# A change to a kernel

A Trainium2 kernel in raw Bass. Each change is traced through the code before it is run; then its result is given, and at the end why.

## The inputs

From the reference program:

~~~python
kernel_name = 'mk_metaformer_d2_conv_nhwc256_r4_8f92ba'
~~~

The reference program's inputs, by name, type and shape:

~~~text
x: float32 [4, 16, 16, 64]
L0_conv_Wq: float32 [64, 64]
L0_conv_Wk: float32 [64, 64]
L0_conv_Wv: float32 [64, 64]
L0_conv_w_lr: float32 [64]
L0_conv_w_forget: float32 [64]
L0_conv_w_eta: float32 [64]
L0_conv_w1_0: float32 [64, 128]
L0_conv_w2_0: float32 [128, 64]
L0_conv_w1_1: float32 [64, 128]
L0_conv_w2_1: float32 [128, 64]
L0_ffn_Wr: float32 [64, 8]
L0_ffn_br: float32 [8]
L0_ffn_ln_g: float32 [8, 64]
L0_ffn_ln_b: float32 [8, 64]
L0_ffn_W1: float32 [8, 64, 256]
L0_ffn_b1: float32 [8, 256]
L0_ffn_W2: float32 [8, 256, 64]
L0_ffn_b2: float32 [8, 64]
L1_conv_w1: float32 [1, 1, 64, 16]
L1_conv_b1: float32 [1, 1, 1, 16]
L1_conv_w2: float32 [3, 3, 64, 16]
L1_conv_b2: float32 [1, 1, 1, 16]
L1_conv_w3: float32 [1, 1, 64, 1]
L1_conv_b3: float32 [1, 1, 1, 1]
L1_ffn_U_i: float32 [64, 64]
L1_ffn_V_i: float32 [64, 64]
L1_ffn_b_i: float32 [64]
L1_ffn_U_f: float32 [64, 64]
L1_ffn_V_f: float32 [64, 64]
L1_ffn_b_f: float32 [64]
L1_ffn_U_c: float32 [64, 64]
L1_ffn_V_c: float32 [64, 64]
L1_ffn_b_c: float32 [64]
L1_ffn_U_o: float32 [64, 64]
L1_ffn_V_o: float32 [64, 64]
L1_ffn_b_o: float32 [64]
~~~

## The kernel

This version passes the check below. Parts that the changes do not touch are left out, as marked.

~~~python
from contextlib import ExitStack
import concourse.bass as bass
from concourse import mybir
import numpy as np
F32 = mybir.dt.float32
ALU = mybir.AluOpType
ACT = mybir.ActivationFunctionType
AX = mybir.AxisListType.X
B, T, C, D = 4, 16, 16, 64
DE = 128
NTOK = B * T * C
NT = NTOK // 128
E, H, HC = 8, 256, 2
W = 16
S = W * W
PADW = W + 2
KAPPA = 0.044715
RT2PI = float(np.sqrt(2.0 / np.pi))
CH = 16
FILL, FILL_N = 3, 512
LEAD = 6
AFTER = (8, 14, 10, 4, 0, 20, 4, 28)
BUSY = (10, 4, 4, 2, 2, 0, 5, 5, 4, 0, 4, 2)
MEM_UN = 4
TP = T + MEM_UN
def wide(ap, n):
    return bass.AP(ap.tensor, ap.offset, [*ap.ap, [0, n]])
def mid(ap, n):
    return bass.AP(ap.tensor, ap.offset, [ap.ap[0], [0, n], *ap.ap[1:]])
def build(nc, i_, out):
    with ExitStack() as ctx:
        def sb(name, shape):
            return ctx.enter_context(nc.sbuf_tensor(name, shape, F32))
        names = {}
        def sem(name):
            if name not in names:
                names[name] = ctx.enter_context(nc.semaphore(name))
            return names[name]
        bk = ctx.enter_context(nc.psum_tensor("bk", [128, 8, 512], F32))
        ident = sb("ident", [128, 128])
        wqkv = sb("wqkv", [128, 3 * D])
        wgate = sb("wgate", [128, 3])
        gaff = sb("gaff", [3, 2])
        gsel = sb("gsel", [3, 3, 128])
        memw = sb("memw", [128, 2 * DE])
        wr = sb("wr", [128, E])
        br = sb("br", [128, E])
        lng = sb("lng", [D, E])
        lnb = sb("lnb", [D + 1, E])
        w1 = sb("w1", [D + 1, E, H])
        w1g = sb("w1g", [128, E, H])
        w2 = sb("w2", [128, E, HC, D])
        b2 = sb("b2", [E, D])
        c1p = sb("c1p", [D + 1, 4, D + 1])
        c1last = sb("c1last", [D + 1, D + 1])
        cw = sb("cw", [128, 6, 9, 128])
        cb2 = sb("cb2", [128, 1])
        w3 = sb("w3", [128, D])
        b3 = sb("b3", [128, 1])
        lu = sb("lu", [D + 1, 3, D])
        lv = sb("lv", [D, 3, D])
        notfirst = sb("notfirst", [128, NT * E])
        xs = sb("xs", [128, NT, D])
        xc = sb("xc", [128, NT, D])
        bst = sb("bst", [128, NT, 6])
        mv = sb("mv", [128, NT, 2])
        xn = sb("xn", [128, NT, D])
        st = sb("st", [128, NT])
        rs = sb("rs", [128, NT])
        sd = sb("sd", [128, NT])
        nt = sb("nt", [128, 2 * NT])
        qkv2 = sb("qkv2", [128, NT, 2])
        xnT = sb("xnT", [128, NTOK])
        gS = sb("gS", [3, NTOK])
        gsum = sb("gsum", [3, B * T])
        glin = sb("glin", [3, B * T])
        gates = sb("gates", [128, 3, B, TP])
        lrtok = sb("lrtok", [128, TP])
        qksq = sb("qksq", [128, NT, 2 * D])
        qkr = sb("qkr", [128, NT, 2])
        KK = sb("KK", [128, NT, 2 * D])
        QV = sb("QV", [128, NT, 2 * D])
# ... lines 83 to 90 left out
        def part(base, n, k):
            return mem[:, base:base + n * k].rearrange("p (n k) -> p n k", n=n)
        WB = B * 2 * DE
        P = part(0, B, 2 * DE)
        M = part(WB, B, 2 * DE)
        Me = part(2 * WB, B, 2 * DE)
        Pf = part(3 * WB, B, 2 * DE)
        Q = part(4 * WB, B, 2 * DE)
# ... lines 99 to 119 left out
        FW = sb("FW", [128, 2 * DE])
# ... lines 121 to 123 left out
        XT = KK
        x2A = sb("x2A", [128, NTOK])
        t1T = sb("t1T", [128, NTOK])
        L = sb("L", [128, NT, E])
# ... lines 128 to 140 left out
        yT = [sb(f"yT{n}", [128, NTOK // 2]) for n in range(2)]
        fold = sb("fold", [128, D])
        pick3 = sb("pick3", [128, E])
        halves = QV[:, :, :].rearrange("p n c -> p (n c)")
        W3 = halves[:, 0:NTOK // 2].bitcast(mybir.dt.bfloat16)
        sel = halves[:, NTOK // 2:NTOK].bitcast(mybir.dt.bfloat16)
        rest = KK[:, :, :].rearrange("p n c -> p (n c)")
        c1a = sb("c1a", [D + 1, D + 1])
        c1b = sb("c1b", [D + 1, D + 1])
        xcT = x2A[0:D + 1]
        img = [sb(f"img{n}", [128, PADW, PADW]) for n in range(2)]
        zim = [sb(f"zim{n}", [128, PADW, PADW]) for n in range(2)]
        rz = [sb(f"rz{n}", [128, S]) for n in range(2)]
        sc0 = sb("sc0", [128, NT, D + 1])
        b3n = sb("b3n", [128, 1])
        A3 = part(3 * WB - NT * D, NT, D)
        scanned = part(3 * WB, NT, D + 1)
        prod = part(4 * WB, NT, D + 1)
        t3T = part(0, S, B)[0:D + 1]
        hist = part(S * B, S + 1, B)[0:D + 1]
        lvh = sb("lvh", [D + 1, 3, D])
        gp = sb("gp", [D, B, 3])
        og = sb("og", [D, B])
        cs = bk[0:D, 4, 0:6 * B].rearrange("p (n b k) -> p n b k", n=2, b=B)
        warm = sb("warm", [1, 2])
        idle = ctx.enter_context(nc.sbuf_tensor("idle", [128, 128 + FILL_N], mybir.dt.bfloat16))
        def inner(t):
            return t[:, 1:1 + W, 1:1 + W]
        block = ctx.enter_context(nc.Block())
        @block.sync
        def _(sp):
            sp.dma_start(xs[:, :, :], i_["x"]).then_inc(sem("ld_x"), 16)
            for dst, key, s in ((ident[:, :], "ident", "ld_id"), (wqkv[:, :], "wqkv", "ld_a"), (wgate[:, :], "wgate", "ld_a"),
                                (gaff[:, :], "gaff", "ld_g"), (gsel[:, :, :], "gsel", "ld_g"), (memw[:, :], "memw", "ld_m"),
                                (lng[:, :], "lng", "ld_w1"), (lnb[:, :], "lnb", "ld_w1"), (w1[:, :, :], "w1", "ld_w1"),
                                (w2[:, :, :, :], "w2", "ld_w2"), (b2[:, :], "b2", "ld_w2"),
                                (wr[D:128, :], "wr", "ld_r"), (br[:, :], "br", "ld_r"), (notfirst[:, :], "notfirst", "ld_r"),
                                (c1p[:, :, :], "c1p", "ld_c1"), (c1last[:, :], "c1last", "ld_c1"),
                                (w3[:, :], "w3", "ld_3"), (b3[:, :], "b3", "ld_3"), (cb2[:, :], "cb2", "ld_3"),
                                (lu[:, :, :], "lu", "ld_l"), (lv[:, :, :], "lv", "ld_l"),
                                (cw[:, :, :, :], "cw", "ld_cw")):
                sp.dma_start(dst, i_[key]).then_inc(sem(s), 16)
            sp.wait_ge(sem("x_done"), 1)
            sp.dma_start(out, xs[:, :, :]).then_inc(sem("stored"), 16)
            sp.wait_ge(sem("stored"), 16)
        @block.gpsimd
        def _(pool):
            nc.gpsimd.memset(idle[:, :], 0.0)
            nc.gpsimd.memset(xnT[:, :], 0.0).then_inc(sem("idle"), 1)
            for t in (*kcur, h1T, dT, dh1T):
                nc.gpsimd.memset(t[:, :, :], 0.0)
            nc.gpsimd.memset(M[:, :, :], 0.0)
            nc.gpsimd.memset(gates[:, :, :, :], 0.0)
            nc.gpsimd.memset(lrtok[:, :], 0.0)
            nc.gpsimd.memset(kk[:, :, S:], 0.0)
            nc.gpsimd.memset(vT[:, :, S:], 0.0)
            nc.gpsimd.memset(sc0[:, :, :], 0.0)
            nc.gpsimd.memset(gp[:, :, :], 0.0)
            for t in (*img, *zim):
                nc.gpsimd.memset(t[:, :, :], 0.0)
            nc.gpsimd.memset(qq[:, :], 0.0)
            nc.gpsimd.memset(warm[:, :], 0.0).then_inc(sem("cleared"), 1)
            def prefetch(t, n):
                nc.gpsimd.tensor_copy(kcur[n][:, :, 0:C], kview(kk, t))
                nc.gpsimd.tensor_copy(vcur[n][:, :, :], kview(vT, t))
                nc.gpsimd.tensor_copy(gcur[n][:, :, :], gates[:, :, :, bass.ds(t, 1)].rearrange("p g b o -> p g (b o)"))
                nc.gpsimd.tensor_copy(lrcur[n][:, :], lrtok[:, bass.ds(t, 1)]).then_inc(sem("pre"), 1)
            def kview(tile, t, lo=0):
                return tile[lo:128, :, bass.ds(t * C, C)]
            pool.wait_ge(sem("cleared"), 1)
            pool.wait_ge(sem("gates"), 5)
            pool.wait_ge(sem("kkT_a"), 2)
            pool.wait_ge(sem("kkT_v"), 2)
            prefetch(0, 0)
            with nc.gpsimd.Fori(0, T, MEM_UN) as i:
                for u in range(MEM_UN):
                    t = i + u
                    n = u % 2
                    pool.wait_ge(sem("pre"), t + 1)
                    pool.wait_ge(sem("m_new"), t + 1)
                    nc.gpsimd.tensor_tensor(Me[:, :, :], M[:, :, :], wide(gcur[n][:, 0, :], 2 * DE), ALU.mult)
                    nc.gpsimd.tensor_tensor(Pf[:, :, :], P[:, :, :], wide(gcur[n][:, 1, :], 2 * DE),
                                            ALU.mult).then_inc(sem("decayed"), 1)
                    pool.wait_ge(sem("decayed"), t + 1)
                    nc.gpsimd.tensor_tensor(Q[:, :, :], Pf[:, :, :], Me[:, :, :], ALU.add).then_inc(sem("Q"), 1)
                    prefetch(t + 1, 1 - n)
            pool.wait_ge(sem("pre"), T + 1)
            nc.gpsimd.memset(h1F[0:D, :], 0.0).then_inc(sem("h1F_zeros"), 1)
            nc.gpsimd.memset(w1g[:, :, :], 0.0)
            nc.gpsimd.memset(x2A[:, :], 0.0).then_inc(sem("zeros"), 1)
            pool.wait_ge(sem("zeros"), 1)
            pool.wait_ge(sem("ld_w1"), 48)
            nc.gpsimd.tensor_tensor(w1g[0:D, :, :], w1[0:D, :, :], wide(lng[:, :], H), ALU.mult).then_inc(sem("w1g"), 1)
            pool.wait_ge(sem("f_y"), 2)
            pool.wait_ge(sem("w1g"), 1)
            nc.gpsimd.memset(W3, 0.0).then_inc(sem("zeros3"), 1)
            nc.gpsimd.memset(hist[:, :, :], 0.0).then_inc(sem("h_zeros"), 1)
        @block.tensor
        def _(pe):
            up = ident[64:128, 64:128]
            def busy(count, bank):
                for _ in range(count):
                    nc.tensor.matmul(bk[:, bank, 0:512], idle[:, 0:128], idle[:, 128:128 + 512], start=True, stop=True)
            def keep_busy(place, bank):
                for _ in range(BUSY[place]):
                    nc.tensor.matmul(bk[:, bank, 0:256], idle[:, 0:128], idle[:, 128:128 + 256], start=True, stop=True)
            pe.wait_ge(sem("idle"), 1)
            busy(AFTER[2], 7)
            pe.wait_ge(sem("ld_id"), 16)
# ... lines 250 to 347 left out
                    def grad21(b):
                        r = slice(32 * b, 32 * b + C)
                        nc.tensor.matmul(bk[:, 4 + b, 192:256], g1tok[r, :], dtok[r, :], start=True, stop=True)
# ... lines 351 to 400 left out
            for n in range(NT):
                if n % 4 == 0:
                    pe.wait_ge(sem("f_g1"), n // 4 + 1)
                nc.tensor.matmul(bk[:, n // 4, (n % 4) * D:(n % 4 + 1) * D], g1F[:, n * 128:(n + 1) * 128], FW[:, DE + D:2 * DE],
                                 start=True, stop=False)
                ins = nc.tensor.matmul(bk[:, n // 4, (n % 4) * D:(n % 4 + 1) * D], h1F[:, n * 128:(n + 1) * 128], ident[:, 64:128],
                                       start=False, stop=True)
                if n % 4 == 3:
                    ins.then_inc(sem("f_y"), 1)
# ... lines 410 to 435 left out
            def up_proj(g):
                for c in range(HC):
                    k = g * HC + c
                    if k >= 4:
                        pe.wait_ge(sem("hT"), k - 3)
                    nc.tensor.matmul(bk[:, 4 + k % 4, :], w1g[:, g % E, c * 128:(c + 1) * 128],
                                     x2A[:, g // E * 512:(g // E + 1) * 512], start=True, stop=True).then_inc(sem("hid_ps"), 1)
            def spread(g):
                if g >= 2:
                    pe.wait_ge(sem("hw"), g - 1)
                nc.tensor.matmul(bk[:, g % 2, :], sel[:, g % E * 128:(g % E + 1) * 128], W3[:, g // E * 512:(g // E + 1) * 512],
                                 start=True, stop=True).then_inc(sem("spread"), 1)
            def down_proj(g):
                hf, e = g // E, g % E
                if e == 0:
                    nc.tensor.matmul(bk[0:D, 2 + hf, :], b2[:, :], W8T[:, hf * 512:(hf + 1) * 512], start=True, stop=False,
                                     skip_group_check=True)
                pe.wait_ge(sem("hw"), g + 1)
                for c in range(HC):
                    ins = nc.tensor.matmul(bk[c * D:(c + 1) * D, 2 + hf, :], w2[:, e, c, :], hT[:, e, c, :],
                                           start=(e == 0 and c == 1), stop=(e == E - 1), skip_group_check=True)
                ins.then_inc(sem("down"), 1)
            def back(hf):
                pe.wait_ge(sem("yT"), hf + 1)
                for j in range(4):
                    ins = nc.tensor.matmul(bk[:, 2 + hf, j * D:(j + 1) * D], yT[hf][:, j * 128:(j + 1) * 128], fold[:, :],
                                           start=True, stop=True)
                ins.then_inc(sem("back"), 1)
# ... lines 464 to 493 left out
            for g in range(2):
# ... lines 495 to 497 left out
                ins.then_inc(sem("c1out"), 1)
            def taps(bank, kind, src, first, last):
                for k in range(9):
                    ins = nc.tensor.matmul(bk[:, bank, 0:S], cw[:, kind, k, :], src[:, k // 3:k // 3 + W, k % 3:k % 3 + W],
                                           start=(first and k == 0), stop=(last and k == 8), skip_group_check=True)
                return ins
            busy(AFTER[6], 0)
            pe.wait_ge(sem("ld_cw"), 16)
            pe.wait_ge(sem("img"), 2)
            taps(0, 0, img[0], True, False)
            taps(0, 1, img[1], False, True).then_inc(sem("z_ps"), 1)
            taps(1, 3, img[1], True, False)
            pe.wait_ge(sem("z"), 1)
            taps(0, 2, zim[0], False, True).then_inc(sem("z_ps"), 1)
            pe.wait_ge(sem("z"), 2)
            taps(1, 4, zim[0], False, True).then_inc(sem("z_ps"), 1)
            pe.wait_ge(sem("z"), 3)
            taps(1, 5, zim[1], False, True).then_inc(sem("z_ps"), 1)
            for g in range(2):
                pe.wait_ge(sem("rz"), g + 1)
                for c in range(2):
                    ins = nc.tensor.transpose(bk[:, 2 + g, c * 128:(c + 1) * 128], rz[g][:, c * 128:(c + 1) * 128], ident[:, :])
                ins.then_inc(sem("A3_ps"), 1)
            busy(AFTER[7], 0)
            pe.wait_ge(sem("ln"), 3)
            for n in range(NT):
                ins = nc.tensor.transpose(bk[0:D, 4 + n // 4, (n % 4) * 128:(n % 4 + 1) * 128], xn[:, n, :], ident[:, :])
                if n % 4 == 3:
                    ins.then_inc(sem("t3T_ps"), 1)
            pe.wait_ge(sem("ld_l"), 32)
            pe.wait_ge(sem("t3T"), 3)
            gate_at = ((0, 0), (0, D), (1, 0))
            def inputs_part(chunk, g):
                k, row = gate_at[g]
                nc.tensor.matmul(bk[row:row + D, 2 * (chunk % 2) + k, 0:CH * B], lu[:, g, :], t3T[:, chunk * CH:(chunk + 1) * CH, :],
                                 start=True, stop=False, skip_group_check=True)
            def recurrent(s, g):
                k, row = gate_at[g]
                c = s % CH * B
                return nc.tensor.matmul(bk[row:row + D, 2 * (s // CH % 2) + k, c:c + B], lvh[:, g, :], hist[:, s, :],
                                        start=False, stop=True, skip_group_check=True)
            for g in range(3):
                inputs_part(0, g)
            pe.wait_ge(sem("h_zeros"), 1)
            for s in range(S):
                pe.wait_ge(sem("h_new"), s + 1)
                recurrent(s, 0)
                recurrent(s, 1).then_inc(sem("gates_ig"), 1)
                recurrent(s, 2).then_inc(sem("gate_o"), 1)
                fills = FILL
                if 2 <= s % CH < 5 and s // CH + 1 < S // CH:
                    inputs_part(s // CH + 1, s % CH - 2)
                    fills = max(fills - 1, 0)
                for _ in range(fills if s + 1 < S else 0):
                    nc.tensor.matmul(bk[0:D, 5, 0:FILL_N], idle[:, 0:D], idle[:, 128:128 + FILL_N], start=True, stop=True)
            pe.wait_ge(sem("h_new"), S + 1)
            for n in range(NT):
                b, c = n // 2, n % 2
                ins = nc.tensor.transpose(bk[:, 7, n * D:(n + 1) * D], hist[0:D, 1 + c * 128:1 + (c + 1) * 128, b], ident[0:D, 0:D])
            ins.then_inc(sem("hs_ps"), 1)
        @block.scalar
        def _(act):
            def table(f):
                nc.scalar.activation(warm[:, 0:1], warm[:, 1:2], f)
            def root(n):
                act.wait_ge(sem("var"), n)
                nc.scalar.activation(sd[:, :], rs[:, :], ACT.Sqrt).then_inc(sem("std"), 1)
            act.wait_ge(sem("cleared"), 1)
            table(ACT.Sqrt)
            root(1)
            for n in range(2):
                act.wait_ge(sem("xnT_ps"), n + 1)
                nc.scalar.copy(xnT[0:D, n * 512:(n + 1) * 512], bk[0:D, n, :]).then_inc(sem("xnT"), 1)
            act.wait_ge(sem("qkv_ps"), 4)
            qkv = bk[:, 4:8, 0:384].rearrange("p k (n c) -> p k n c", n=2)
# ... lines 573 to 578 left out
            for n in range(2):
                act.wait_ge(sem("glog"), n + 1)
                nc.scalar.activation(gS[:, n * 512:(n + 1) * 512], bk[0:3, 2 + n, :], ACT.Tanh, scale=0.5).then_inc(sem("gS"), 1)
            act.wait_ge(sem("kkT_ps"), 1)
            nc.scalar.copy(kk[:, 0:2, 0:S], bk[:, 0, :].rearrange("p (b s) -> p b s", b=2)).then_inc(sem("kkT_a"), 1)
# ... lines 584 to 586 left out
            def tokens(t):
                return t.rearrange("p (b c) -> p b c", b=B)[:, :, 0:C]
            with nc.scalar.Fori(0, T, MEM_UN) as i:
                for u in range(MEM_UN):
# ... lines 591 to 595 left out
                    act.wait_ge(sem("ktok_ps"), t1)
                    nc.scalar.activation(ktok[:, :], bk[:, 2, 448:448 + D], ACT.Copy, scale=lr).then_inc(sem("ktok"), 1)
                    act.wait_ge(sem("g0T_ps"), t1)
                    nc.scalar.copy(g0T[:, :, :], tokens(bk[:, 0, 0:128])).then_inc(sem("g0T"), 1)
                    act.wait_ge(sem("w11T_ps"), t1)
                    nc.scalar.copy(w11T[:, :, :].rearrange("p b e -> p (b e)"), bk[:, 3, 256:512]).then_inc(sem("w11T"), 1)
                    act.wait_ge(sem("a0u"), t1)
                    nc.scalar.activation(a0t[:, :], a0u[:, :], ACT.Tanh, scale=RT2PI * KAPPA).then_inc(sem("a0t"), 1)
                    act.wait_ge(sem("a0t"), t1)
                    nc.scalar.activation(a0s[:, :], a0t[:, :], ACT.Square).then_inc(sem("a0tq"), 1)
# ... lines 606 to 612 left out
                    act.wait_ge(sem("h1tok_ps"), t1)
                    nc.scalar.activation(h1tok[:, :], bk[:, 0, 128:128 + D], ACT.Copy, scale=lr).then_inc(sem("h1tok"), 1)
                    act.wait_ge(sem("a1u"), t1)
                    nc.scalar.activation(a1t[:, :], a1u[:, :], ACT.Tanh, scale=RT2PI * KAPPA).then_inc(sem("a1t"), 1)
                    act.wait_ge(sem("a1t"), t1)
                    nc.scalar.activation(a1s[:, :], a1t[:, :], ACT.Square).then_inc(sem("a1tq"), 1)
                    act.wait_ge(sem("w20T_ps"), t1)
                    nc.scalar.mul(w20T[64:128, :, :].rearrange("p b e -> p (b e)"), bk[0:D, 6, :], 0.5).then_inc(sem("w20T"), 1)
                    act.wait_ge(sem("dtok_ps"), t1)
                    nc.scalar.activation(dtok[:, :], bk[:, 0, 192:192 + D], ACT.Copy, scale=lr).then_inc(sem("dtok"), 1)
                    act.wait_ge(sem("da1T_ps"), t1)
                    nc.scalar.copy(da1T[:, :, :], tokens(bk[:, 1, 256:384])).then_inc(sem("da1T"), 1)
                    act.wait_ge(sem("dh1tok_ps"), t1)
                    nc.scalar.activation(dh1tok[:, :], bk[:, 0, 256:256 + D], ACT.Copy, scale=lr).then_inc(sem("dh1tok"), 1)
            for n in range(2):
                act.wait_ge(sem("f_a0"), n + 1)
# ... lines 629 to 646 left out
            def gelus(g):
                if g >= E:
                    act.wait_ge(sem("down"), g - E + 1)
                for c in range(HC):
                    act.wait_ge(sem("hid_ps"), g * HC + c + 1)
                    nc.scalar.activation(hT[:, g % E, c, :], bk[:, 4 + (g * HC + c) % 4, :], ACT.Gelu).then_inc(sem("hT"), 1)
            act.wait_ge(sem("md"), 1)
            nc.scalar.activation(p1[:, :], md[:, :], ACT.Tanh, scale=0.5).then_inc(sem("p12"), 1)
            for g in range(3):
                gelus(g)
# ... lines 657 to 661 left out
            table(ACT.Sqrt)
            root(4)
            for n in range(2):
                act.wait_ge(sem("xcT_ps"), n + 1)
                nc.scalar.copy(xcT[0:D, n * 512:(n + 1) * 512], bk[0:D, 4 + n, :]).then_inc(sem("xcT"), 1)
            for g in range(2):
                act.wait_ge(sem("c1out"), g + 1)
                nc.scalar.activation(inner(img[g]), bk[:, 2 + g, 0:S].rearrange("p (y x) -> p y x", x=W), ACT.Relu).then_inc(sem("img"), 1)
            act.wait_ge(sem("ld_3"), 48)
            act.wait_ge(sem("z"), 2)
            nc.scalar.activation(rz[0][:, :], bk[:, 0, 0:S], ACT.Relu, bias=cb2[:, 0:1]).then_inc(sem("rz"), 1)
            act.wait_ge(sem("z_ps"), 4)
            nc.scalar.activation(rz[1][:, :], bk[:, 1, 0:S], ACT.Relu, bias=cb2[:, 0:1]).then_inc(sem("rz"), 1)
            root(5)
            table(ACT.Tanh)
            act.wait_ge(sem("rec_init"), 1)
            for s in range(S):
                cols = slice(s % CH * B, (s % CH + 1) * B)
                bank = 2 * (s // CH % 2)
                act.wait_ge(sem("gates_ig"), s + 1)
                nc.scalar.activation(gp[:, :, 0:2], wide(bk[0:D, bank, cols], 2), ACT.Tanh)
                nc.scalar.activation(bk[0:D, 6, 1:3 * B:3], bk[D:2 * D, bank, cols], ACT.Tanh, scale=0.5).then_inc(sem("in_gate"), 1)
                act.wait_ge(sem("gate_o"), s + 1)
                nc.scalar.activation(og[:, :], bk[0:D, bank + 1, cols], ACT.Tanh, scale=0.5)
                act.wait_ge(sem("c_new"), s + 1)
                nc.scalar.activation(bk[0:D, 6, 16:16 + B], cs[:, s % 2, :, 2], ACT.Tanh, scale=0.5).then_inc(sem("tanh_c"), 1)
        @block.vector
        def _(dve):
            links, norms = [0], [0]
            def link(ins):
                links[0] += 1
                ins.then_inc(sem("dve"), 1)
                dve.wait_ge(sem("dve"), links[0])
            def newton(y, v, tmp):
                link(nc.vector.tensor_tensor(tmp, y, y, ALU.mult))
                link(nc.vector.scalar_tensor_tensor(tmp, tmp, -0.5, v, ALU.mult, ALU.mult))
                link(nc.vector.scalar_tensor_tensor(y, tmp, 1.5, y, ALU.add, ALU.mult))
            def rstd():
                norms[0] += 1
                dve.wait_ge(sem("std"), norms[0])
                link(nc.vector.reciprocal(sd[:, :], sd[:, :]))
                newton(sd[:, :], rs[:, :], nt[:, 0:NT])
            def norm(src, dst, eps, signal):
# ... lines 705 to 709 left out
                link(ins)
                nc.vector.tensor_scalar(rs[:, :], mv[:, :, 1], eps, None, ALU.add).then_inc(sem("var"), 1)
                nc.vector.tensor_tensor(xc[:, :, :], src, wide(mv[:, :, 0], D), ALU.subtract)
                rstd()
                ins = nc.vector.tensor_tensor(dst, xc[:, :, :], wide(sd[:, :], D), ALU.mult)
                if signal:
                    ins.then_inc(sem(signal), 1)
                return ins
            dve.wait_ge(sem("ld_x"), 16)
            norm(xs[:, :, :], xn[:, :, :], 1e-6, "ln")
# ... lines 720 to 722 left out
            link(nc.vector.tensor_reduce(qkr[:, :, :], qksq[:, :, :].rearrange("p n (a c) -> p n a c", a=2), AX, ALU.add))
            nc.vector.tensor_scalar(qkv2[:, :, :], qkr[:, :, :], 1e-24, None, ALU.max).then_inc(sem("qk_sq"), 1)
            dve.wait_ge(sem("qk_n"), 1)
            link(nc.vector.reciprocal(qkr[:, :, :], qkr[:, :, :]))
            newton(qkr[:, :, :], qkv2[:, :, :], nt[:, :].rearrange("p (n a) -> p n a", a=2))
            qkv = bk[:, 4:8, 0:384].rearrange("p k (n c) -> p k n c", n=2)
            def unit(dst, a):
                return nc.vector.tensor_tensor(dst.rearrange("p (k n) c -> p k n c", n=2), qkv[:, :, :, a * D:(a + 1) * D],
                                               wide(qkr[:, :, a].rearrange("p (k n) -> p k n", n=2), D), ALU.mult)
            unit(KK[:, :, 0:D], 1)
            unit(KK[:, :, D:2 * D], 1).then_inc(sem("KK"), 1)
# ... lines 734 to 798 left out
            link(nc.vector.tensor_tensor(FW[:, :], FW2[:, 0, :], FW2[:, 1, :], ALU.add))
            nc.vector.tensor_scalar(FW[:, :], FW[:, :], 1.0 / B, None, ALU.mult).then_inc(sem("FW"), 1)
            dve.wait_ge(sem("zeros"), 1)
            nc.vector.memset(x2A[D:D + 1, :], 1.0).then_inc(sem("x2A"), 1)
            dve.wait_ge(sem("ld_3"), 48)
            nc.vector.tensor_scalar(sc0[:, :, 1:D], mid(w3[:, 0:D - 1], NT), 1.0, None, ALU.add)
            for n in range(2):
                dve.wait_ge(sem("f_h1_ps"), n + 1)
                nc.vector.tensor_tensor(h1F[64:128, n * 512:(n + 1) * 512], bk[64:128, 4 + n, :], qq[0:D, n * 512:(n + 1) * 512],
                                        ALU.add).then_inc(sem("f_h1"), 1)
            for n in range(2):
# ... lines 810 to 812 left out
                link(ins)
            link(norm(xs[:, :, :], XT[:, :, D:2 * D], 1e-5, None))
            link(nc.vector.tensor_tensor(st[:, :], sd[:, :], sd[:, :], ALU.mult))
            link(nc.vector.tensor_tensor(rs[:, :], mv[:, :, 1], st[:, :], ALU.mult))
            nc.vector.tensor_scalar(rs[:, :], rs[:, :], 1e-5, None, ALU.add).then_inc(sem("var"), 1)
            rstd()
            nc.vector.tensor_tensor(XT[:, :, 0:D], XT[:, :, D:2 * D], wide(sd[:, :], D), ALU.mult).then_inc(sem("XT"), 1)
            for n in range(2):
                dve.wait_ge(sem("XT_ps"), n + 1)
# ... lines 822 to 824 left out
            def first_max(src, m, pick):
                link(nc.vector.tensor_reduce(m[:, :], src[:, :, :], AX, ALU.max))
                link(nc.vector.tensor_tensor(eq[:, :, :], src[:, :, :], wide(m[:, :], E), ALU.is_equal))
                flat = "p n e -> p (n e)"
                link(nc.vector.tensor_tensor_scan(cum[:, :, :].rearrange(flat), notfirst[:, :], eq[:, :, :].rearrange(flat),
                                                  0.0, ALU.mult, ALU.add))
                link(nc.vector.scalar_tensor_tensor(pick[:, :, :], cum[:, :, :], 1.0, eq[:, :, :], ALU.is_equal, ALU.mult))
            first_max(L, m1, pick1)
            link(nc.vector.scalar_tensor_tensor(L2[:, :, :], pick1[:, :, :], -3.0e38, L[:, :, :], ALU.mult, ALU.add))
            first_max(L2, m2, pick2)
            nc.vector.tensor_tensor(md[:, :], m1[:, :], m2[:, :], ALU.subtract).then_inc(sem("md"), 1)
            dve.wait_ge(sem("p12"), 1)
            nc.vector.tensor_scalar(p2[:, :], p1[:, :], -0.5, 0.5, ALU.mult, ALU.add)
            link(nc.vector.tensor_scalar(p1[:, :], p1[:, :], 0.5, 0.5, ALU.mult, ALU.add))
            link(nc.vector.tensor_tensor(pick1[:, :, :], pick1[:, :, :], wide(p1[:, :], E), ALU.mult))
            link(nc.vector.tensor_tensor(pick2[:, :, :], pick2[:, :, :], wide(p2[:, :], E), ALU.mult))
            nc.vector.tensor_tensor(W8[:, :, :], pick1[:, :, :], pick2[:, :, :], ALU.add).then_inc(sem("W8"), 1)
            nc.vector.tensor_tensor(fold[:, :], ident[:, 0:D], ident[:, D:2 * D], ALU.add)
            link(nc.vector.tensor_tensor(pick3[:, :], ident[:, 0:E], ident[:, 32:32 + E], ALU.add))
            link(nc.vector.tensor_tensor(pick3[:, :], pick3[:, :], ident[:, 64:64 + E], ALU.add))
            nc.vector.tensor_copy(sel.rearrange("p (e m) -> p e m", e=E), wide(pick3[:, :], 128)).then_inc(sem("sel"), 1)
            nc.vector.memset(t3T[D:D + 1, :, :], 1.0).then_inc(sem("t3T"), 1)
            dve.wait_ge(sem("ld_l"), 32)
            nc.vector.memset(lvh[D:D + 1, :, :], 0.0)
            nc.vector.tensor_scalar(lvh[0:D, :, :], lv[:, :, :], 0.5, None, ALU.mult)
            dve.wait_ge(sem("ld_3"), 48)
            nc.vector.tensor_scalar(b3n[:, :], b3[:, :], -1.0, None, ALU.mult)
            dve.wait_ge(sem("zeros3"), 1)
            def split(n):
                cols = slice(n * 512, (n + 1) * 512)
                dve.wait_ge(sem("W8T"), n + 1)
                link(nc.vector.tensor_copy(W3[0:E, cols], W8T[:, cols]))
                link(nc.vector.tensor_tensor(rest[32:32 + E, cols], W8T[:, cols], W3[0:E, cols], ALU.subtract))
                link(nc.vector.tensor_copy(W3[32:32 + E, cols], rest[32:32 + E, cols]))
                nc.vector.tensor_tensor(W3[64:64 + E, cols], rest[32:32 + E, cols], W3[32:32 + E, cols],
                                        ALU.subtract).then_inc(sem("W3"), 1)
            split(0)
            def add_back(hf):
                dve.wait_ge(sem("back"), hf + 1)
                link(nc.vector.tensor_tensor(xs[:, 4 * hf:4 * hf + 4, :], xs[:, 4 * hf:4 * hf + 4, :],
                                             bk[:, 2 + hf, 0:4 * D].rearrange("p (n d) -> p n d", n=4), ALU.add))
            for g in range(2 * E):
                dve.wait_ge(sem("hT"), (g + 1) * HC)
                dve.wait_ge(sem("spread"), g + 1)
                nc.vector.tensor_tensor(hT[:, g % E, :, :], hT[:, g % E, :, :], mid(bk[:, g % 2, :], HC), ALU.mult).then_inc(sem("hw"), 1)
                if g == 1:
# ... lines 871 to 880 left out
            nc.vector.tensor_tensor(xs[:, :, :], xs[:, :, :], xn[:, :, :], ALU.add)
            for k, (need, bank) in enumerate(((1, 0), (2, 0), (3, 1))):
                dve.wait_ge(sem("z_ps"), need)
                nc.vector.tensor_scalar(inner(zim[bank]), bk[:, bank, 0:S].rearrange("p (y x) -> p y x", x=W), cb2[:, 0:1], None,
                                        ALU.add).then_inc(sem("z"), 1)
            for g in range(2):
                dve.wait_ge(sem("A3_ps"), g + 1)
                for c in range(2):
                    ins = nc.vector.tensor_copy(A3[:, c::2, 32 * g:32 * g + 32],
                                                bk[:, 2 + g, c * 128:(c + 1) * 128].rearrange("p (q o) -> p q o", q=B))
                link(ins)
            link(nc.vector.tensor_tensor(prod[:, :, 1:D + 1], A3[:, :, :], mid(w3[:, :], NT), ALU.mult))
            link(nc.vector.tensor_reduce(st[:, :], prod[:, :, 1:D + 1], AX, ALU.add))
            link(nc.vector.tensor_scalar(prod[:, :, 0:1], wide(st[:, :], 1), -1.0, b3n[:, 0:1], ALU.mult, ALU.add))
            link(nc.vector.tensor_tensor_scan(scanned[:, :, :].rearrange("p n d -> p (n d)"), sc0[:, :, :].rearrange("p n d -> p (n d)"),
                                              prod[:, :, :].rearrange("p n d -> p (n d)"), 0.0, ALU.mult, ALU.subtract))
            link(nc.vector.tensor_tensor(xs[:, :, :], xs[:, :, :], scanned[:, :, 0:D], ALU.add))
            norm(xs[:, :, :], xn[:, :, :], 1e-5, "ln")
            for n in range(2):
                dve.wait_ge(sem("t3T_ps"), n + 1)
                for c in range(2):
                    ins = nc.vector.tensor_copy(
                        t3T[0:D, c * 128:(c + 1) * 128, 2 * n:2 * n + 2].rearrange("p s b -> p b s"),
                        bk[0:D, 4 + n, :].rearrange("p (b c s) -> p b c s", b=2, c=2)[:, :, c, :])
                ins.then_inc(sem("t3T"), 1)
            link(nc.vector.memset(bk[0:D, 6, 0:32], 0.0))
            nc.vector.memset(bk[0:D, 6, 2:3 * B:3], 1.0).then_inc(sem("rec_init"), 1)
            nc.vector.memset(og[:, :], 0.0).then_inc(sem("h_new"), 1)
            flat3 = "p b k -> p (b k)"
            for s in range(S):
                c_t = cs[:, s % 2, :, :]
                dve.wait_ge(sem("in_gate"), s + 1)
                if s:
                    dve.wait_ge(sem("hc"), s)
                nc.vector.tensor_tensor_scan(c_t.rearrange(flat3), bk[0:D, 6, 0:3 * B], gp[:, :, :].rearrange(flat3),
                                             0.0, ALU.mult, ALU.add).then_inc(sem("c_new"), 1)
                dve.wait_ge(sem("tanh_c"), s + 1)
                nc.vector.scalar_tensor_tensor(hist[0:D, s + 1, :], og[:, :], 1.0, bk[0:D, 6, 16:16 + B],
                                               ALU.add, ALU.mult).then_inc(sem("h_new"), 1)
                if s + 1 < S:
                    dve.wait_ge(sem("h_new"), s + 2)
                    nc.vector.scalar_tensor_tensor(gp[:, :, 2], hist[0:D, s + 1, :], 0.5, c_t[:, :, 2], ALU.mult,
                                                   ALU.mult).then_inc(sem("hc"), 1)
            dve.wait_ge(sem("hs_ps"), 1)
            nc.vector.scalar_tensor_tensor(xs[:, :, :], bk[:, 7, :].rearrange("p (n d) -> p n d", n=NT), 0.5, xs[:, :, :],
                                           ALU.mult, ALU.add).then_inc(sem("x_done"), 1)
def layouts(a):
    f = np.float32
    x = np.asarray(a["x"], f)
    o = {"x": np.ascontiguousarray(x.reshape(NT, 128, D).transpose(1, 0, 2))}
    o["ident"] = np.eye(128, dtype=f)
    pad = ((0, 128 - D), (0, 0))
    o["wqkv"] = np.pad(np.concatenate([a["L0_conv_Wq"], a["L0_conv_Wk"], a["L0_conv_Wv"]], axis=1), pad)
    o["wgate"] = np.pad(np.stack([a["L0_conv_w_eta"], a["L0_conv_w_forget"], a["L0_conv_w_lr"]], axis=1), pad)
    lr = -0.1 * 2.0 / (C * D)
    o["gaff"] = np.array([[0.5 / C, 0.5], [-0.5 / C, 0.5], [lr * 0.5 / C, lr * 0.5]], f)
    o["gsel"] = np.repeat(np.eye(3, dtype=f)[:, :, None], 128, axis=2)
    o["memw"] = np.concatenate([np.concatenate([a["L0_conv_w1_0"], a["L0_conv_w1_1"]], axis=0),
                                a["L0_conv_w2_0"], a["L0_conv_w2_1"]], axis=1)
    o["wr"] = np.asarray(a["L0_ffn_Wr"])
    o["br"] = np.repeat(np.asarray(a["L0_ffn_br"])[None, :], 128, axis=0)
    o["lng"] = np.asarray(a["L0_ffn_ln_g"]).T
    o["lnb"] = np.concatenate([np.asarray(a["L0_ffn_ln_b"]).T, np.ones((1, E), f)], axis=0)
    o["w1"] = np.concatenate([np.asarray(a["L0_ffn_W1"]).transpose(1, 0, 2), np.asarray(a["L0_ffn_b1"])[None]], axis=0)
    o["w2"] = np.asarray(a["L0_ffn_W2"]).reshape(E, HC, 128, D).transpose(2, 0, 1, 3)
    o["b2"] = np.asarray(a["L0_ffn_b2"])
    nf = np.ones((128, NT, E), f)
    nf[:, :, 0] = 0.0
    o["notfirst"] = nf.reshape(128, NT * E)
    w1, b1 = np.asarray(a["L1_conv_w1"])[0, 0], np.asarray(a["L1_conv_b1"])[0, 0, 0]
    ps = np.zeros((4, D + 1, D + 1), f)
    for g in range(4):
        ps[g] = np.eye(D + 1, dtype=f)
        ps[g][:, 16 * g:16 * g + 16] = np.concatenate([w1, b1[None, :]], axis=0)
    o["c1p"] = ps.transpose(2, 0, 1)
    o["c1last"] = ps[3]
    w2 = np.asarray(a["L1_conv_w2"]).reshape(9, D, 16).transpose(1, 0, 2)
    cw = np.zeros((6, B, 32, 9, B, 2, 16), f)
    for q in range(B):
        lo, hi = w2[0:32], w2[32:64]
        cw[0, q, :, :, q, 0] = lo
        cw[0, q, 16:, :, q, 1] = lo[16:]
        cw[1, q, :, :, q, 0] = hi
        cw[1, q, :, :, q, 1] = hi
        cw[2, q, :16, :, q, 1] = lo[:16]
        cw[3, q, :, :, q, 0] = hi
        cw[3, q, 16:, :, q, 1] = hi[16:]
        cw[4, q, :, :, q, 0] = lo
        cw[4, q, :, :, q, 1] = lo
        cw[5, q, :16, :, q, 1] = hi[:16]
    o["cw"] = cw.reshape(6, 128, 9, 128).transpose(1, 0, 2, 3)
    o["cb2"] = np.tile(np.asarray(a["L1_conv_b2"]).reshape(16), 8)[:, None]
    o["w3"] = np.repeat(np.asarray(a["L1_conv_w3"]).reshape(1, D), 128, axis=0)
    o["b3"] = np.repeat(np.asarray(a["L1_conv_b3"]).reshape(1, 1), 128, axis=0)
    o["lu"] = np.stack([np.concatenate([a["L1_ffn_U_" + g], np.asarray(a["L1_ffn_b_" + g])[None]], axis=0) for g in "cio"], axis=1)
    o["lv"] = np.stack([np.asarray(a["L1_ffn_V_" + g]) for g in "cio"], axis=1)
    return {k: np.ascontiguousarray(v) for k, v in o.items()}
def kernel(**inputs):
    import concourse.bacc as _bacc
    from concourse.bass_utils import run_bass_kernel_spmd as _run
    nc = _bacc.Bacc("TRN2", target_bir_lowering=False, num_devices=1)
    arrays, aps = {}, {}
    for name, v in layouts(inputs).items():
        arrays[f"in_{name}"] = v
        aps[name] = nc.dram_tensor(f"in_{name}", v.shape, mybir.dt.from_np(v.dtype), kind="ExternalInput").ap()
    out = nc.dram_tensor("out", (128, NT, D), F32, kind="ExternalOutput").ap()
    build(nc, aps, out)
    r = _run(nc, [arrays], core_ids=[0])
    got = r.results[0]["out"]
    return np.ascontiguousarray(got.transpose(1, 0, 2)).reshape(B, T, C, D)
~~~

## The check

Each version is built for the chip and then run in the instruction-level simulator with its race detector on. The run must end, and the outputs must be finite and agree with the reference within bounds. A version can fail by a data race, a semaphore race, a deadlock, NaN or inf, wrong values, a read of memory that it has not written, or a refusal by the build. The simulator fills memory that was never written with NaN and refuses most reads of bytes that still belong to an earlier tile.

## Change 1, to the kernel above

~~~diff
--- before.py
+++ after.py
@@ -57,8 +57,8 @@
         cb2 = sb("cb2", [128, 1])
         w3 = sb("w3", [128, D])
         b3 = sb("b3", [128, 1])
-        lu = sb("lu", [D + 1, 3, D])
-        lv = sb("lv", [D, 3, D])
+        lu = sb("lu", [D + 1, 4, D])
+        lv = sb("lv", [D, 4, D])
         notfirst = sb("notfirst", [128, NT * E])
         xs = sb("xs", [128, NT, D])
         xc = sb("xc", [128, NT, D])
@@ -158,8 +158,8 @@
         prod = part(4 * WB, NT, D + 1)
         t3T = part(0, S, B)[0:D + 1]
         hist = part(S * B, S + 1, B)[0:D + 1]
-        lvh = sb("lvh", [D + 1, 3, D])
-        gp = sb("gp", [D, B, 3])
+        lvh = sb("lvh", [D + 1, 4, D])
+        gi = sb("gi", [128, 16])
         og = sb("og", [D, B])
         cs = bk[0:D, 4, 0:6 * B].rearrange("p (n b k) -> p n b k", n=2, b=B)
         warm = sb("warm", [1, 2])
@@ -195,7 +195,6 @@
             nc.gpsimd.memset(kk[:, :, S:], 0.0)
             nc.gpsimd.memset(vT[:, :, S:], 0.0)
             nc.gpsimd.memset(sc0[:, :, :], 0.0)
-            nc.gpsimd.memset(gp[:, :, :], 0.0)
             for t in (*img, *zim):
                 nc.gpsimd.memset(t[:, :, :], 0.0)
             nc.gpsimd.memset(qq[:, :], 0.0)
@@ -526,30 +525,26 @@
                     ins.then_inc(sem("t3T_ps"), 1)
             pe.wait_ge(sem("ld_l"), 32)
             pe.wait_ge(sem("t3T"), 3)
-            gate_at = ((0, 0), (0, D), (1, 0))
-            def inputs_part(chunk, g):
-                k, row = gate_at[g]
-                nc.tensor.matmul(bk[row:row + D, 2 * (chunk % 2) + k, 0:CH * B], lu[:, g, :], t3T[:, chunk * CH:(chunk + 1) * CH, :],
-                                 start=True, stop=False, skip_group_check=True)
-            def recurrent(s, g):
-                k, row = gate_at[g]
+            def inputs_part(chunk, k):
+                nc.tensor.matmul(bk[:, 2 * (chunk % 2) + k, 0:CH * B], lu[:, 2 * k:2 * k + 2, :].rearrange("p a c -> p (a c)"),
+                                 t3T[:, chunk * CH:(chunk + 1) * CH, :], start=True, stop=False, skip_group_check=True)
+            def recurrent(s, k):
                 c = s % CH * B
-                return nc.tensor.matmul(bk[row:row + D, 2 * (s // CH % 2) + k, c:c + B], lvh[:, g, :], hist[:, s, :],
-                                        start=False, stop=True, skip_group_check=True)
-            for g in range(3):
-                inputs_part(0, g)
+                return nc.tensor.matmul(bk[:, 2 * (s // CH % 2) + k, c:c + B], lvh[:, 2 * k:2 * k + 2, :].rearrange("p a c -> p (a c)"),
+                                        hist[:, s, :], start=False, stop=True, skip_group_check=True)
+            for k in range(2):
+                inputs_part(0, k)
             pe.wait_ge(sem("h_zeros"), 1)
             for s in range(S):
                 pe.wait_ge(sem("h_new"), s + 1)
-                recurrent(s, 0)
-                recurrent(s, 1).then_inc(sem("gates_ig"), 1)
-                recurrent(s, 2).then_inc(sem("gate_o"), 1)
+                recurrent(s, 0).then_inc(sem("gates_ig"), 1)
+                recurrent(s, 1).then_inc(sem("gate_o"), 1)
                 fills = FILL
-                if 2 <= s % CH < 5 and s // CH + 1 < S // CH:
-                    inputs_part(s // CH + 1, s % CH - 2)
-                    fills = max(fills - 1, 0)
+                if s % CH in (4, 10) and s // CH + 1 < S // CH:
+                    inputs_part(s // CH + 1, s % CH // 10)
+                    fills = FILL - 1
                 for _ in range(fills if s + 1 < S else 0):
-                    nc.tensor.matmul(bk[0:D, 5, 0:FILL_N], idle[:, 0:D], idle[:, 128:128 + FILL_N], start=True, stop=True)
+                    nc.tensor.matmul(bk[:, 5, 0:FILL_N], idle[:, 0:128], idle[:, 128:128 + FILL_N], start=True, stop=True)
             pe.wait_ge(sem("h_new"), S + 1)
             for n in range(NT):
                 b, c = n // 2, n % 2
@@ -679,8 +674,7 @@
                 cols = slice(s % CH * B, (s % CH + 1) * B)
                 bank = 2 * (s // CH % 2)
                 act.wait_ge(sem("gates_ig"), s + 1)
-                nc.scalar.activation(gp[:, :, 0:2], wide(bk[0:D, bank, cols], 2), ACT.Tanh)
-                nc.scalar.activation(bk[0:D, 6, 1:3 * B:3], bk[D:2 * D, bank, cols], ACT.Tanh, scale=0.5).then_inc(sem("in_gate"), 1)
+                nc.scalar.activation(gi[:, 2:2 + 3 * B:3], bk[:, bank, cols], ACT.Tanh).then_inc(sem("in_gate"), 1)
                 act.wait_ge(sem("gate_o"), s + 1)
                 nc.scalar.activation(og[:, :], bk[0:D, bank + 1, cols], ACT.Tanh, scale=0.5)
                 act.wait_ge(sem("c_new"), s + 1)
@@ -847,6 +841,8 @@
             dve.wait_ge(sem("ld_l"), 32)
             nc.vector.memset(lvh[D:D + 1, :, :], 0.0)
             nc.vector.tensor_scalar(lvh[0:D, :, :], lv[:, :, :], 0.5, None, ALU.mult)
+            nc.vector.tensor_scalar(lvh[0:D, 1, :], lv[:, 1, :], 0.25, None, ALU.mult)
+            nc.vector.tensor_scalar(lu[:, 1, :], lu[:, 1, :], 0.5, None, ALU.mult)
             dve.wait_ge(sem("ld_3"), 48)
             nc.vector.tensor_scalar(b3n[:, :], b3[:, :], -1.0, None, ALU.mult)
             dve.wait_ge(sem("zeros3"), 1)
@@ -903,23 +899,24 @@
                         t3T[0:D, c * 128:(c + 1) * 128, 2 * n:2 * n + 2].rearrange("p s b -> p b s"),
                         bk[0:D, 4 + n, :].rearrange("p (b c s) -> p b c s", b=2, c=2)[:, :, c, :])
                 ins.then_inc(sem("t3T"), 1)
-            link(nc.vector.memset(bk[0:D, 6, 0:32], 0.0))
-            nc.vector.memset(bk[0:D, 6, 2:3 * B:3], 1.0).then_inc(sem("rec_init"), 1)
+            link(nc.vector.memset(gi[:, :], 0.0))
+            nc.vector.memset(gi[0:D, 1:1 + 3 * B:3], 1.0)
+            link(nc.vector.memset(gi[D:2 * D, 3:3 + 3 * B:3], 1.0))
+            nc.vector.memset(bk[0:D, 6, 0:32], 0.0).then_inc(sem("rec_init"), 1)
             nc.vector.memset(og[:, :], 0.0).then_inc(sem("h_new"), 1)
-            flat3 = "p b k -> p (b k)"
             for s in range(S):
                 c_t = cs[:, s % 2, :, :]
                 dve.wait_ge(sem("in_gate"), s + 1)
                 if s:
                     dve.wait_ge(sem("hc"), s)
-                nc.vector.tensor_tensor_scan(c_t.rearrange(flat3), bk[0:D, 6, 0:3 * B], gp[:, :, :].rearrange(flat3),
+                nc.vector.tensor_tensor_scan(c_t.rearrange("p b k -> p (b k)"), gi[0:D, 0:3 * B], gi[D:2 * D, 2:2 + 3 * B],
                                              0.0, ALU.mult, ALU.add).then_inc(sem("c_new"), 1)
                 dve.wait_ge(sem("tanh_c"), s + 1)
                 nc.vector.scalar_tensor_tensor(hist[0:D, s + 1, :], og[:, :], 1.0, bk[0:D, 6, 16:16 + B],
                                                ALU.add, ALU.mult).then_inc(sem("h_new"), 1)
                 if s + 1 < S:
                     dve.wait_ge(sem("h_new"), s + 2)
-                    nc.vector.scalar_tensor_tensor(gp[:, :, 2], hist[0:D, s + 1, :], 0.5, c_t[:, :, 2], ALU.mult,
+                    nc.vector.scalar_tensor_tensor(gi[D:2 * D, 4:4 + 3 * B:3], hist[0:D, s + 1, :], 0.5, c_t[:, :, 2], ALU.mult,
                                                    ALU.mult).then_inc(sem("hc"), 1)
             dve.wait_ge(sem("hs_ps"), 1)
             nc.vector.scalar_tensor_tensor(xs[:, :, :], bk[:, 7, :].rearrange("p (n d) -> p n d", n=NT), 0.5, xs[:, :, :],
@@ -972,8 +969,8 @@
     o["cb2"] = np.tile(np.asarray(a["L1_conv_b2"]).reshape(16), 8)[:, None]
     o["w3"] = np.repeat(np.asarray(a["L1_conv_w3"]).reshape(1, D), 128, axis=0)
     o["b3"] = np.repeat(np.asarray(a["L1_conv_b3"]).reshape(1, 1), 128, axis=0)
-    o["lu"] = np.stack([np.concatenate([a["L1_ffn_U_" + g], np.asarray(a["L1_ffn_b_" + g])[None]], axis=0) for g in "cio"], axis=1)
-    o["lv"] = np.stack([np.asarray(a["L1_ffn_V_" + g]) for g in "cio"], axis=1)
+    o["lu"] = np.stack([np.concatenate([a["L1_ffn_U_" + g], np.asarray(a["L1_ffn_b_" + g])[None]], axis=0) for g in "cioo"], axis=1)
+    o["lv"] = np.stack([np.asarray(a["L1_ffn_V_" + g]) for g in "cioo"], axis=1)
     return {k: np.ascontiguousarray(v) for k, v in o.items()}
 def kernel(**inputs):
     import concourse.bacc as _bacc
~~~

### Trace

1. Hunks in order.
- `lu` becomes [65, 4, 64] and `lv` [64, 4, 64].
- `lvh` becomes [65, 4, 64]; `gp` goes; `gi` [128, 16] is new in SBUF.
- Pool loses the `gp` memset.
- PE: two 128-column matmuls per chunk and per step into banks `2*(chunk%2)+k`; prefetch at `s % CH` 4 and 10; fills cover 128 partitions of bank 5; semaphores `gates_ig`, `gate_o`.
- ACT: one Tanh into `gi[:, 2:14:3]` replaces two activations; `in_gate`.
- DVE: two new scalings, of `lvh[0:D, 1, :]` and `lu[:, 1, :]`.
- DVE: memsets of `gi`; the scan reads `gi` twice; the `hc` instruction writes `gi[D:2*D, 4:16:3]`.
- Host: gate order "cioo".

2. Shapes. The host arrays are [65, 4, 64] and [64, 4, 64], matching the tiles; `ld_l` still gets two DMAs, 32. `lu[:, 2k:2k+2, :]` flattens to [65, 128], contiguous; the moving operand `t3T[:, chunk*16:(chunk+1)*16, :]` is [65, 64]; the output is [128, 64], inside one bank. Slices of `gi`: 2:14:3 gives 2, 5, 8, 11; 1:13:3 gives 1, 4, 7, 10; 3:15:3 gives 3, 6, 9, 12; 4:16:3 gives 4, 7, 10, 13. All four have B = 4 elements below 16. Space grows by under 1 KiB a partition.

3. Removed memset. It carried no increment or wait; `cleared` stays on the `warm` memset. The zero start that `gp[:, :, 2]` supplied now comes from `link(nc.vector.memset(gi[:, :], 0.0))`.

4. Arithmetic of the scan, state = data0 · state + data1. data0 is `gi[0:64, 0:12]`: per b, column 3b is 0, 3b+1 is 1, 3b+2 is tanh(c gate) = g. data1 is `gi[64:128, 2:14]`: column 2+3b is tanh of the i gate = ti, 3+3b is 1, 4+3b is the carried term. The states are ti, ti+1, then g(1+ti)+hc. The old order gave g, ti·g+g, then +hc: the same value at index 2. The dropped `scale=0.5` is folded into the weights: `lu[:, 1, :]` times 0.5, bias row included, and 0.25 for `lvh`. Values agree.

5. Accumulation groups. Chunk 0 uses banks 0 and 1. At s = 4, `inputs_part(1, 0)` starts bank 2; at s = 10, `10 // 10 = 1` starts bank 3. At s = 20, chunk 2 starts bank 0, at s = 26 bank 1. The last prefetches are s = 228 and 234 (chunk 15, banks 2 and 3); at s = 244, 15+1 < 16 fails. Could a `start=True` clear the bits of a group in use? It always lands in the other bank pair and covers all four quadrants it writes. Could it overwrite a bank ACT still reads? At s = 20 PE has passed `h_new >= 21`, which follows `tanh_c` 20, well after the reads of step 15. Within a step, PE at s+1 waits `h_new >= s+2`, behind `tanh_c` s+1, whose instruction follows both ACT gate reads on the queue, a chain the diff leaves alone. Bank 5 holds only fill output in the printed loop.

6. Semaphore counts. `gates_ig`, `gate_o`, `in_gate`, `c_new`, `tanh_c` each get one increment a step: 1 at s = 0, 129 at s = 128, 256 at s = 255. `h_new` reaches 257, `hc` 255. Waits match; no cycle is added.

7. Ordering on `gi`. Does ACT overwrite `gi` before the previous scan has read it? The write at s+1 waits `gates_ig >= s+2`, PE waited `h_new >= s+2`, which needs `tanh_c` s+1, which waited `c_new >= s+1`, the scan's completion. The `hc` write waits `h_new >= s+2`, also behind the scan; the next scan waits `hc >= s+1`. ACT writes columns 2, 5, 8, 11 and `hc` columns 4, 7, 10, 13: disjoint. At the start, the second `link` waits on the upper-half memset, issued after the unlinked lower-half one, and ACT waits `rec_init`. The scan at s = 0 sits behind that link. This place closes.

8. The new scalings and their neighbours. `tensor_scalar(lvh[0:D, :, :], lv, 0.5, ...)` writes all four gates; the next line, `tensor_scalar(lvh[0:D, 1, :], lv[:, 1, :], 0.25, ...)`, rewrites gate 1 with no `link` between. Is this write-after-write ordered? The Trainium skill, VectorE: DVE Perf Modes, records stale data for a same-engine read after a write without a semaphore; for two writes the Trainium skill does not say. The race detector may report it: a possible data race at run time. The in-place scaling of `lu` follows `wait_ge(ld_l, 32)`, and PE reads `lu` after `t3T >= 3`, incremented by DVE instructions behind many later links. `norm` is partly left out and is not relied on.

9. Legality of the scan's operands. The old scan read `bk[0:D, 6, 0:3*B]` from PSUM and `gp` from SBUF: one SBUF input. The new one reads `gi[0:D, 0:12]`, starting at partition 0, and `gi[D:2*D, 2:14]`, starting at partition 64, both in SBUF, quadrants 0 and 2. The Trainium skill, VectorE: DVE Perf Modes, states that the compiler back end compares the start partitions of the SBUF inputs of `tensor_tensor_scan` and refuses the instruction with NCC_IBIR297 when they differ; the exemption is for a pointer scalar in PSUM. Here the initial value is the immediate 0.0, so the exemption does not apply. The same page warns that such an instruction can hang the chip with a later Vector instruction.

10. Does the passing code contradict the rule? `h1F[64:128]` is written from PSUM `bk[64:128]` and one SBUF input `qq[0:D]`: one SBUF input only. In `split`, `rest[32:40]` is written from `W8T[:, cols]` and `W3[0:E]`, and the last subtract reads `rest[32:40]` and `W3[32:40]`, equal starts; only outputs move. The new `hc` instruction has one SBUF input, `hist[0:D]`, one PSUM input `c_t`, and an output at partition 64, which the rule does not compare. The scan is the sole offender, in all 256 steps.

11. Weighing. The mismatched SBUF start partitions in the scan are present in the instruction stream on every schedule and are met when the kernel is built for the chip, before any simulation. The unlinked rewrite of `lvh[0:D, 1, :]` is only possible as a race and would come second, at run time. Values, counts and banks hold. The forecast is a refusal by the build at the `tensor_tensor_scan`.

Verdict before the run: the build refuses it (chance of passing: 7 in 100).

### Result

The version failed with a data race.

~~~text
RaceCondition: Single-core race (core 0)
WRITE(lvh) without proper synchronization with prior op WRITE(lvh) which is DVE instruction #384, but this WRITE is only synchronized with DVE instructions through #380.
Prior Instruction I-4932 : DVE TensorScalarPtr out=[dt.float32@lvh_set:[[256, 64], [1, 256]]] in=[dt.float32@lv_set:[[256, 64], [1, 256]], 0.5] op0=AluOpType.mult reverse0=False op1=AluOpType.bypass reverse1=False apply_transpose=False is_tensor_scalar_addr=False is_scalar_tensor_tensor=False is_tensor_tensor_scan=False negate_second_output=False 
Current Instruction I-4933 : DVE TensorScalarPtr out=[dt.float32@lvh_set+64:[[256, 64], [1, 64]]] in=[dt.float32@lv_set+64:[[256, 64], [1, 64]], 0.25] op0=AluOpType.mult reverse0=False op1=AluOpType.bypass reverse1=False apply_transpose=False is_tensor_scalar_addr=False is_scalar_tensor_tensor=False is_tensor_tensor_scan=False negate_second_output=False 
~~~

## Trying a fix

Step 8 found this: I-4933, the 0.25 scaling of `lvh[0:D, 1, :]`, overwrites part of the output of I-4932 (#384), while DVE is synchronized only through #380. A repair can make it wait for the first scaling's completion; a `link` there supplies that.

~~~diff
--- before.py
+++ after.py
@@ -841,5 +841,5 @@
             dve.wait_ge(sem("ld_l"), 32)
             nc.vector.memset(lvh[D:D + 1, :, :], 0.0)
-            nc.vector.tensor_scalar(lvh[0:D, :, :], lv[:, :, :], 0.5, None, ALU.mult)
+            link(nc.vector.tensor_scalar(lvh[0:D, :, :], lv[:, :, :], 0.5, None, ALU.mult))
             nc.vector.tensor_scalar(lvh[0:D, 1, :], lv[:, 1, :], 0.25, None, ALU.mult)
             nc.vector.tensor_scalar(lu[:, 1, :], lu[:, 1, :], 0.5, None, ALU.mult)
~~~

The link increments `dve` on the 0.5 scaling and waits for it, so the rewrite of gate 1 cannot overlap it. `links` counts itself, so later waits stay right. The `lu` scaling and the `gi` memsets need no further wait. The remaining risk is the scan with SBUF inputs at partitions 0 and 64, which the failed run did not report; it may have stopped before reaching it. A pass is likely. Chance of passing: 88 in 100.

The patched version passed the check.

The run confirms that the added `link` cures the reported fault: the rewrite of gate 1 now waits for the first scaling to complete, and every gate keeps its factor. It gives up the overlap of that scaling with the DVE work after it. The patched version was not run on a chip. The scan still takes SBUF inputs at partitions 0 and 64; this check accepts them, which does not clear step 9's compiler rule or hang warning.

## Why change 1 failed

The deciding rule comes from the message: two overlapping writes by DVE need a completion wait or an explicit drain between them, and queue order does not count. It is not a rule for every engine: the matmuls that `busy` issues rewrite one bank with no wait between them, and the check passes them. Before the change the 0.5 line was the sole printed writer of `lvh[0:D]`; the neighbouring memset covers partition 64 alone. Were the writes to land reversed, gate 1 would keep 0.5 in place of 0.25. Whether a chip can do that is unsettled; not run.

The trace in hindsight. Step 8 found the pair, "rewrites gate 1 with no `link` between", but graded it "a possible data race", and step 11 ranked it second. The missing wait holds on every schedule: nothing stands between the two lines, and the code's `link` helper exists for such same-engine neighbours.

Steps 9 to 11 assumed that this build applies NCC_IBIR297, a check of the compiler back end. `kernel` builds with `target_bir_lowering=False`; nothing printed shows whether that flag is why no refusal came. "Met when the kernel is built for the chip" proved false: the run reached the simulator. The patched version keeps the scan on `gi[0:D, 0:3 * B]` and `gi[D:2 * D, 2:2 + 3 * B]` and passes, so this build does not refuse the form that step 9 cites; the hang on a chip that step 9 mentions is not run. Step 10 judged `W8T` and `qq`, whose definitions are left out. The counts of steps 2, 5 and 6 recount correctly.

To carry over. When a change adds a raw Bass DVE instruction that rewrites part of what an earlier DVE instruction wrote, check that a wait before the rewrite covers the completion of the earlier write, directly or through a later increment, or that an explicit drain stands between them, and count the absence of both as a certain race in this check. Rank a compiler back-end refusal above it only where the code shows that the build runs that check.
